# A change to a kernel

A Trainium2 kernel in raw Bass for eight cores. Each change is traced through the code before it is run; then its result is given, and at the end why.

## The inputs

From the reference program:

~~~python
kernel_name = 'mk_sandwich_d2_jaxref_1024_06e271'
~~~

The reference program's inputs, by name, type and shape, before any split over the cores:

~~~text
L0_attn_x: float32 [8, 2048, 1024]
L0_attn_W_qkv: float32 [1024, 3072]
L0_attn_b_qkv: float32 [3072]
L0_attn_W_vconv: float32 [1024, 3]
L0_ffn_W1: float32 [4096, 1024]
L0_ffn_b1: float32 [4096]
L0_ffn_W2: float32 [1024, 4096]
L0_ffn_b2: float32 [1024]
L1_attn_basis: float32 [1024, 256]
L1_attn_q_coeffs: float32 [256, 256]
L1_attn_k_coeffs: float32 [256, 256]
L1_attn_v_coeffs: float32 [256, 256]
L1_attn_o_coeffs: float32 [256, 256]
L1_attn_decay_logit: float32 []
L1_attn_out_scale: float32 []
L1_ffn_ln1_w: float32 [1024]
L1_ffn_ln1_b: float32 [1024]
L1_ffn_ln2_w: float32 [1024]
L1_ffn_ln2_b: float32 [1024]
L1_ffn_smha_sim: float32 [1024, 8]
L1_ffn_smha_gates: float32 [8]
L1_ffn_q_proj: float32 [8, 1024, 128]
L1_ffn_k_proj: float32 [8, 1024, 128]
L1_ffn_v_proj: float32 [8, 1024, 128]
L1_ffn_o_proj: float32 [8, 128, 1024]
L1_ffn_moe_sim: float32 [1024, 8]
L1_ffn_moe_gates: float32 [8]
L1_ffn_w1: float32 [8, 1024, 1024]
L1_ffn_w2: float32 [8, 1024, 1024]
~~~

## The kernel

This version passes the check below. Parts that the changes do not touch are left out, as marked.

~~~python
import numpy as np
from contextlib import ExitStack
import concourse.bass as bass
import concourse.mybir as mybir
from concourse.bass_utils import run_bass_kernel_spmd
F32 = mybir.dt.float32
BF16 = mybir.dt.bfloat16
AF = mybir.ActivationFunctionType
ALU = mybir.AluOpType
AX = mybir.AxisListType
T = 2048
D = 1024
NT = T // 128
ND = D // 128
EPS = 1e-5
REG1 = 40960
REG2 = 73728
REG3 = 106496
REG4 = 139264
REG5 = 172032
WS = 204800
INPUT_SPECS = [
# ... lines 23 to 53 left out
    def __init__(self, eng, sem):
        self.eng = eng
        self.sem = sem
        self.n = 0
    def link(self, ins):
        self.n += 1
        ins.then_inc(self.sem, 1)
        self.eng.wait_ge(self.sem, self.n)
def build():
    nc = bass.Bass("TRN2", target_bir_lowering=False)
    inp = {}
    for name, shape in INPUT_SPECS:
        inp[name] = nc.dram_tensor(name, shape, F32, kind="ExternalInput").ap()
    out = nc.dram_tensor("out", [T, D], F32, kind="ExternalOutput").ap()
    w1t_sc = nc.dram_tensor("w1t_sc", [4 * D, D], BF16, kind="Internal").ap()
    w2t_sc = nc.dram_tensor("w2t_sc", [D, 4 * D], BF16, kind="Internal").ap()
    x1_sc = nc.dram_tensor("x1_sc", [T, D], F32, kind="Internal").ap()
    x4_sc = nc.dram_tensor("x4_sc", [T, D], F32, kind="Internal").ap()
    def sem(name):
        return nc.alloc_semaphore(name)
    def sb(name, shape, dtype):
        return nc.alloc_sbuf_tensor(name, shape, dtype)
    def at(name, shape, dtype, offset):
        return nc.alloc_sbuf_tensor_at(name, shape, dtype, offset=offset)
    def ps(scope, name, shape, dtype):
        return scope.enter_context(nc.psum_tensor(name, shape, dtype))
    idbf = sb("idbf", [128, 128], BF16)
# ... lines 81 to 83 left out
    sm = sb("sm", [128, 16], F32)
    ssum = sb("ssum", [128, 2], F32)
    sq_scr = sb("sq_scr", [128, D], F32)
    bqkv_row = sb("bqkv_row", [1, 3 * D], BF16)
    wv_pp = sb("wv_pp", [128, 24], F32)
    asums = sb("asums", [128, 64], F32)
    taus = sb("taus", [128, 4], F32)
    tot_sb = sb("tot_sb", [1, 2], F32)
# ... lines 92 to 95 left out
    b1_pp = sb("b1_pp", [128, 32], F32)
# ... lines 97 to 104 left out
    sim_b = [sb("sim1_b", [128, 64], BF16), sb("sim2_b", [128, 64], BF16)]
# ... lines 106 to 114 left out
    idf32 = sb("idf32", [128, 128], F32)
# ... lines 116 to 119 left out
    a1ln = at("a1ln", [128, D], BF16, REG1 - 4096)
    tmd = at("tmd", [128, D], BF16, REG1 - 2048)
    b2_bc = at("b2_bc", [128, D], F32, REG1 - 4096)
    NSLOT, NSLOT1 = 6, 2
    tw = at("tw", [128, NSLOT * 1024], F32, REG1)
    tw1 = at("tw1", [128, NSLOT1 * 1024], F32, REG5)
    absd = at("absd", [128, 1024], BF16, REG5 + NSLOT1 * 4096)
    thr = at("thr", [128, 1024], F32, REG1 + 24576)
    wtb = [at("wtb%d" % k, [128, 1024], BF16, REG1 + 28672 + 2048 * k) for k in range(2)]
# ... lines 129 to 143 left out
    act_fm = at("act_fm", [128, ND * T], BF16, REG3)
    xt2 = at("xt2", [128, 2 * D], F32, WS)
    tmb = at("tmb", [128, D], BF16, WS + 16384)
    w1c = [at("w1c%d" % k, [128, 8 * 1024], BF16, (REG1, REG2)[k]) for k in range(2)]
    w2c = [at("w2c%d" % k, [128, 8 * 1024], BF16, (REG1, REG2)[k] + 16384) for k in range(2)]
    hf = [at("hf%d" % k, [128, 8 * 512], BF16, WS + 8192 * k) for k in range(2)]
    xr = [at("xr0", [128, D], F32, WS + 16384), sq_scr]
# ... lines 151 to 189 left out
        ps_b0 = ps(z, "ps_b0", [128, 4], F32)
# ... lines 191 to 198 left out
    with ExitStack() as z:
        ps_h = [ps(z, "ps_h%d" % k, [128, 1024], F32) for k in range(2)]
        ps_y = [ps(z, "ps_y%d" % k, [128, 512], F32) for k in range(4)]
# ... lines 202 to 227 left out
    s_fence = sem("fence")
# ... lines 229 to 231 left out
    s_abs = sem("abs_summed")
    s_t = [sem("p2_loaded%d" % k) for k in range(NSLOT)]
    s_wt = sem("ternary_made")
    s_ts = [sem("ternary_stored%d" % k) for k in range(2)]
    s_tsum, s_ttot, s_tscl, s_tbc = sem("tau_sums"), sem("tau_totals"), sem("tau_scaled"), sem("tau_bcast")
# ... lines 237 to 245 left out
        sem(n) for n in ("p_transposed", "p_evicted", "diag_made", "dw_made", "dw_transposed",
                         "dw_evicted", "av_psum", "av_evicted")]
    s_x2 = [sem("xt2_loaded%d" % k) for k in range(2)]
    s_x2add = sem("x2_added")
    s_rows, s_x1 = sem("ffn_biases"), sem("x1_stored")
    s_w1 = [sem("w1t_loaded%d" % k) for k in range(2)]
    s_w2 = [sem("w2t_loaded%d" % k) for k in range(2)]
    s_h, s_hev, s_y, s_yadd = sem("h_psum"), sem("h_gelu"), sem("y_psum"), sem("y_added")
    s_yst, s_yvar, s_yr, s_yb, s_xb, s_x2y = [
        sem(n) for n in ("y_half_stats", "y_var", "y_rstd", "y_shift", "x1_shifted", "x2_made")]
    s_xr = [sem("x1_loaded%d" % k) for k in range(2)]
    s_l1, s_sig, s_cl, s_lnd, s_cb2, s_bc = [
        sem(n) for n in ("l1_loaded", "sigmoids", "decay_clamped", "decay_log", "scal_psum", "scal_bcast")]
# ... lines 259 to 262 left out
        sem(n) for n in ("l1s_psum", "l1s_decayed", "l1s_transposed", "l1s_evicted", "l1r_psum",
                         "l1r_evicted", "l1o_psum", "l1o_evicted")]
    s_x4add, s_x4 = sem("x4_added"), sem("x4_stored")
    s_dcon, s_d0, s_nsq, s_npt, s_nmx, s_nr, s_nb, s_nbe, s_gb, s_d0d = [
        sem(n) for n in ("d_consts", "d_loaded", "sim_squares", "sim_norm_psum", "sim_norm_max", "sim_rnorm",
                         "sim_bcast_psum", "sim_bcast", "gate_bcast_psum", "gate_bcast")]
    s_gps, s_gev, s_gmx, s_grs, s_grelu, s_gexp2, s_grw, s_grt, s_grev = [
        sem(n) for n in ("gate_psum", "gate_evicted", "gate_max", "gate_rnorm", "gate_relu", "gate_exp",
                         "gate_rw", "gate_transposed", "gate_rw_evicted")]
    s_pq, s_bcp, s_bce, s_n1e, s_moa, s_moaev = [
        sem(n) for n in ("proj_loaded", "rw_bcast_psum", "rw_bcast", "n1e_made", "moa_psum", "moa_evicted")]
# ... lines 274 to 276 left out
        sem(n) for n in ("moe_i_psum", "moe_gelu", "moe_scaled", "moe_m_psum", "moe_added")]
# ... lines 278 to 288 left out
    b0_at = [[] for _ in range(NT)]
    todo = list(range(66))
    for i in range(NT):
        for _ in range(6 if i else 3):
            if todo:
                b0_at[i].append(todo.pop(0))
# ... lines 295 to 298 left out
    def outln_ap(i):
        return bass.AP(q_fm, 128 * i, [[ND * T, 128], [T, ND], [1, 128]])
    def sq_like(src):
        if len(src.ap) == 2:
            return sq_scr[:]
        return bass.AP(sq_scr, 0, [[D, 128], [128, ND], [1, 128]])
    def xrow(i):
        return X2[:, i * D:(i + 1) * D]
    def ln_stats_dve(v, ch, n, col, src, f=None):
        m, va, r = st(0, col), st(16, col), st(32, col)
        ax = AX.X if len(src.ap) == 2 else AX.XY
        ins = v.tensor_reduce(m, src, ax, ALU.add)
        if f is not None:
            ins = v.tensor_copy(st(48, col), f)
        ch.link(ins)
        v.wait_ge(s_sq, n + 1)
        v.tensor_reduce(va, sq_like(src), ax, ALU.add).then_inc(s_lnred, 1)
        v.wait_ge(s_lnred, n + 1)
        if f is not None:
            v.tensor_scalar(m, m, st(48, col), 1.0 / D, ALU.mult, ALU.mult)
            ch.link(v.tensor_mul(r, st(48, col), st(48, col)))
            ch.link(v.tensor_scalar(va, va, r, 1.0 / D, ALU.mult, ALU.mult))
        else:
            ch.link(v.tensor_scalar_mul(m, m, 1.0 / D))
            ch.link(v.tensor_scalar_mul(va, va, 1.0 / D))
        ch.link(v.tensor_mul(r, m, m))
        v.tensor_sub(va, va, r).then_inc(s_stat, 1)
    def ln_square_pool(g, n, src):
        if n > 0:
            g.wait_ge(s_lnred, n)
        g.tensor_tensor(sq_like(src), src, src, ALU.mult).then_inc(s_sq, 1)
    def rstd_act(s, ch, stats, c0, c1):
        s.wait_ge(s_stat, stats)
        ch.link(s.activation(lnst[:, 32 + c0:32 + c1], lnst[:, 16 + c0:16 + c1], AF.Ln, bias=eps_t[:, 0:1]))
        s.activation(lnst[:, 32 + c0:32 + c1], lnst[:, 32 + c0:32 + c1], AF.Exp, scale=-0.5).then_inc(s_rstd, 1)
    def st(base, col):
        return lnst[:, base + col:base + col + 1]
    def ln_apply_dve(v, ch, col, src, dst, scaled=False):
        m, r = st(0, col), st(32, col)
        ch.link(v.scalar_tensor_tensor(m, m, -1.0, r, ALU.mult, ALU.mult))
        if scaled:
            ch.link(v.tensor_mul(r, r, st(48, col)))
        return v.tensor_scalar(dst, src, r, m, ALU.mult, ALU.add)
    def transposes_pe(t, n, src, ps_t):
        t.wait_ge(s_app, n + 1)
        if n > 0:
            t.wait_ge(s_trev, n)
        for c in range(ND):
            ins = t.transpose(ps_t[:, c * 128:(c + 1) * 128], src[:, c * 128:(c + 1) * 128], idbf[:])
        ins.then_inc(s_tr, 1)
    def transposes_evict_dve(v, n, i, ps_t, dst):
        v.wait_ge(s_tr, n + 1)
        for c in range(ND):
            ins = v.tensor_copy(dst[:, c * T + i * 128:c * T + (i + 1) * 128], ps_t[:, c * 128:(c + 1) * 128])
        ins.then_inc(s_trev, 1)
    def ln_pass_dve(v, ch, ln0, rs, ap0, src_of, buf, ps_t, dst, with_stats=True):
        if with_stats:
            for i in range(NT):
                ln_stats_dve(v, ch, ln0 + i, i, src_of(i))
        v.wait_ge(s_rstd, rs + 1)
        for i in range(NT):
            if ap0 + i > 0:
                v.wait_ge(s_tr, ap0 + i)
            ln_apply_dve(v, ch, i, src_of(i), buf[:]).then_inc(s_app, 1)
            transposes_evict_dve(v, ap0 + i, i, ps_t, dst)
    def fence(eng, k):
        eng.drain().then_inc(s_fence, 1)
        eng.wait_ge(s_fence, 4 * k)
    def tensor_program(t):
# ... lines 368 to 403 left out
        def scores(i):
            W = 128 * (i + 1)
            for b in range(nblk[i]):
                w0, w1 = b * 512, min(W, b * 512 + 512)
                if i > 0 and b < nblk[i - 1]:
                    t.wait_ge(s_sev, cblk[i - 1] + b + 1)
                for kc in range(ND):
                    ins = t.matmul(ps_s[b][:, 0:w1 - w0], q_fm[:, kc * T + i * 128:kc * T + (i + 1) * 128],
                                   k_fm[:, kc * T + w0:kc * T + w1], start=(kc == 0), stop=(kc == ND - 1))
                ins.then_inc(s_sps, 1)
        scores(0)
        for i in range(NT):
            if i + 1 < NT:
                scores(i + 1)
            if i == 0:
# ... lines 419 to 421 left out
                t.wait_ge(s_tscl, 1)
                t.matmul(ps_b0[:, 2:4], ones_f[:], tot_sb[0:1, 0:2], start=True, stop=True).then_inc(s_tbc, 1)
            t.wait_ge(s_exp, i + 1)
            for bg in range(ngrp[i]):
# ... lines 426 to 451 left out
        for i in range(NT):
            transposes_pe(t, TR_B + i, tmb, ps_tr)
        fence(t, 5)
        def ffn_inner(n):
            c, g_ = n // 4, n % 4
            if g_ == 0:
                t.wait_ge(s_w1[c % 2], 128 * (c // 2 + 1))
            for ipr in range(4):
                k = 4 * n + ipr
                if k >= 2:
                    t.wait_ge(s_hev, 2 * (k - 1))
                for half in range(2):
                    ic = 2 * ipr + half
                    for dc in range(ND):
                        ins = t.matmul(ps_h[ipr % 2][:, half * 512:(half + 1) * 512],
                                       w1c[c % 2][:, dc * 1024 + ic * 128:dc * 1024 + (ic + 1) * 128],
                                       act_fm[:, dc * T + g_ * 512:dc * T + (g_ + 1) * 512],
                                       start=(dc == 0), stop=(dc == ND - 1))
                    ins.then_inc(s_h, 1)
        def ffn_outer(n):
            c, g_ = n // 4, n % 4
            if g_ == 0:
                t.wait_ge(s_w2[c % 2], 128 * (c // 2 + 1))
            t.wait_ge(s_hev, 8 * (n + 1))
            for u in range(4):
                for half in range(2):
                    k = 8 * n + 2 * u + half
                    if k >= 4:
                        t.wait_ge(s_yadd, k - 3)
                    for ic in range(ND):
                        ins = t.matmul(ps_y[k % 4][:], hf[n % 2][:, ic * 512 + u * 128:ic * 512 + (u + 1) * 128],
                                       w2c[c % 2][:, ic * 1024 + half * 512:ic * 1024 + (half + 1) * 512],
                                       start=(ic == 0), stop=(ic == ND - 1))
                    ins.then_inc(s_y, 1)
        ffn_inner(0)
        for n in range(1, 16):
            ffn_inner(n)
            ffn_outer(n - 1)
        ffn_outer(15)
        fence(t, 6)
        t.wait_ge(s_lnd, 1)
        t.matmul(ps_c0[:, 0:1], ones_f[:], scl[0:1, 3:4], start=True, stop=True)
        t.matmul(ps_c0[:, 1:2], ones_f[:], scl[0:1, 1:2], start=True, stop=True).then_inc(s_cb2, 1)
        t.wait_ge(s_l1, 144)
        for n in range(32):
# ... lines 497 to 501 left out
            else:
                x, c, h = (n - 16) // 4, (n - 16) // 2 % 2, n % 2
                src = cf_b[:, x * 512 + c * 256 + h * 128:x * 512 + c * 256 + (h + 1) * 128]
            t.transpose(ps_trC[:, 0:128], src, idbf[:]).then_inc(s_ctr, 1)
        t.wait_ge(s_ctev, 32)
        t.wait_ge(s_bc, 1)
# ... lines 508 to 631 left out
        for g_ in range(4):
# ... lines 633 to 653 left out
        for i in range(NT):
            W = 128 * (i + 1)
# ... lines 656 to 689 left out
        for g_ in range(4):
# ... lines 691 to 740 left out
    def vector_program(v):
        ch = Chain(v, s_dvc)
# ... lines 743 to 761 left out
        for c in range(ND):
# ... lines 763 to 766 left out
            v.scalar_tensor_tensor(cbuf[:, 0:T - 1], vc[:, 1:T], wv_pp[:, c * 3 + 2:c * 3 + 3],
                                   cbuf[:, 0:T - 1], ALU.mult, ALU.add).then_inc(s_cb, 1)
            for half in range(2):
                v.wait_ge(s_ct, 2 * c + half + 1)
# ... lines 771 to 776 left out
        for i in range(NT):
            W = 128 * (i + 1)
# ... lines 779 to 785 left out
            v.wait_ge(s_mask, i + 1)
            v.reduce_max(sm[:, 8:9], S_sb[:, 0:W], AX.X, negate=True).then_inc(s_max, 1)
            for k in b0_at[i]:
                if k == 0:
                    v.wait_ge(s_abs, 64)
                    v.tensor_reduce(sm[:, 9:10], asums[:, 0:32], AX.X, ALU.add)
                    v.tensor_reduce(sm[:, 10:11], asums[:, 32:64], AX.X, ALU.add).then_inc(s_tsum, 1)
                    v.wait_ge(s_ttot, 1)
                    ch.link(v.tensor_scalar_mul(tot_sb[0:1, 0:2], ps_b0[0:1, 0:2], 1.0 / (4096 * D)))
                    v.tensor_scalar(tot_sb[0:1, 0:2], tot_sb[0:1, 0:2], 1e-8, 0.5,
                                    ALU.max, ALU.mult).then_inc(s_tscl, 1)
                    v.wait_ge(s_tbc, 1)
                    v.tensor_copy(taus[:, 0:1], ps_b0[:, 2:3])
                    v.tensor_copy(taus[:, 2:3], ps_b0[:, 3:4])
                    v.tensor_scalar_mul(taus[:, 1:2], ps_b0[:, 2:3], -1.0)
                    ch.link(v.tensor_scalar_mul(taus[:, 3:4], ps_b0[:, 3:4], -1.0))
                elif k >= 2:
                    col = k - 2
                    m, slot = col // 32, col % NSLOT
                    twa = tw[:, slot * 1024:(slot + 1) * 1024]
                    v.wait_ge(s_t[slot], 16 * (col // NSLOT + 1))
                    if col > 0:
                        v.wait_ge(s_wt, col)
                    ch.link(v.tensor_scalar(thr[:], twa, taus[:, 2 * m + 1:2 * m + 2], 1.0, ALU.is_ge, ALU.subtract))
                    if col >= 2:
                        v.wait_ge(s_ts[col % 2], 16 * (col // 2))
                    v.scalar_tensor_tensor(wtb[col % 2][:], twa, taus[:, 2 * m:2 * m + 1], thr[:],
                                           ALU.is_gt, ALU.add).then_inc(s_wt, 1)
# ... lines 814 to 841 left out
        for i in range(NT):
            xa = xt2[:, (i % 2) * D:(i % 2 + 1) * D]
            v.wait_ge(s_x2[i % 2], 16 * (i // 2 + 1))
            v.tensor_add(xrow(i), xa, outln_ap(i)).then_inc(s_x2add, 1)
            v.wait_ge(s_x2add, i + 1)
            ln_stats_dve(v, ch, LN_B + i, i, xrow(i))
        ln_pass_dve(v, ch, LN_B, RS_B, AP_B, xrow, tmb, ps_tr, act_fm, with_stats=False)
        fence(v, 5)
        def y_shift(i):
            o = i % 2
            v.wait_ge(s_yr, i + 1)
            v.scalar_tensor_tensor(brs[:, 3 * o + 2:3 * o + 3], bmv[:, 2 * o:2 * o + 1], -1.0,
                                   brs[:, 3 * o + 1:3 * o + 2], ALU.mult, ALU.mult).then_inc(s_yb, 1)
        def x2_make(i):
            o = i % 2
            v.wait_ge(s_xb, i + 1)
            v.scalar_tensor_tensor(xrow(i), xrow(i), brs[:, 3 * o + 1:3 * o + 2], xr[o][:],
                                   ALU.mult, ALU.add).then_inc(s_x2y, 1)
        v.wait_ge(s_rows, 32)
        v.wait_ge(s_x1, 256)
        for n in range(16):
            c, g_ = n // 4, n % 4
            for u in range(4):
                i = g_ * 4 + u
                o = i % 2
                for half in range(2):
                    k = 8 * n + 2 * u + half
                    dd = X2[:, i * D + half * 512:i * D + (half + 1) * 512]
                    v.wait_ge(s_y, k + 1)
                    if c == 0:
                        v.tensor_add(dd, ps_y[k % 4][:], b2_bc[:, half * 512:(half + 1) * 512]).then_inc(s_yadd, 1)
                    else:
                        v.wait_ge(s_yadd, k - 31)
                        v.tensor_add(dd, dd, ps_y[k % 4][:]).then_inc(s_yadd, 1)
                if c == 3:
                    v.wait_ge(s_yadd, 8 * n + 2 * u + 2)
                    if i >= 2:
                        v.wait_ge(s_x2y, i - 1)
# ... lines 880 to 997 left out
        def affine(wcol):
            v.wait_ge(s_trev, 16 * (4 if wcol == 0 else 5))
            for c in range(ND):
                ch.link(v.tensor_scalar(act_fm[:, c * T:(c + 1) * T], act_fm[:, c * T:(c + 1) * T],
                                        lnw_pp[:, wcol * 8 + c:wcol * 8 + c + 1],
                                        lnw_pp[:, (wcol + 1) * 8 + c:(wcol + 1) * 8 + c + 1], ALU.mult, ALU.add))
# ... lines 1004 to 1038 left out
        for g_ in range(4):
# ... lines 1040 to 1059 left out
        for i in range(NT):
            W = 128 * (i + 1)
# ... lines 1062 to 1084 left out
        for g_ in range(4):
# ... lines 1086 to 1139 left out
    def scalar_program(s):
        ch = Chain(s, s_acc)
        def abs_sum(k):
            slot = k % NSLOT1
            s.wait_ge(s_u[slot], 16 * (k // NSLOT1 + 1))
            if k > 0:
                s.wait_ge(s_abs, k)
            s.activation(absd[:], tw1[:, slot * 1024:(slot + 1) * 1024], AF.Abs,
                         accum_out=asums[:, k:k + 1]).then_inc(s_abs, 1)
        s.wait_ge(s_vconst, 1)
        for k in range(32):
# ... lines 1151 to 1157 left out
        for i in range(NT):
            W = 128 * (i + 1)
# ... lines 1160 to 1167 left out
        rstd_act(s, ch, 48, 0, 16)
        for i in range(NT):
            s.dma_start(out=x1_sc[i * 128:(i + 1) * 128, :], in_=xrow(i)).then_inc(s_x1, 16)
        fence(s, 5)
        s.wait_ge(s_rows, 32)
        def x1_shift(i):
            o = i % 2
            s.wait_ge(s_xr[o], 16 * (i // 2 + 1))
            s.wait_ge(s_yb, i + 1)
            s.activation(xr[o][:], xr[o][:], AF.Identity, bias=brs[:, 3 * o + 2:3 * o + 3]).then_inc(s_xb, 1)
        for n in range(16):
            c, g_ = n // 4, n % 4
            if n >= 2:
                s.wait_ge(s_y, 8 * (n - 1))
            for ic in range(8):
                s.wait_ge(s_h, 8 * n + ic + 1)
                s.activation(hf[n % 2][:, ic * 512:(ic + 1) * 512],
                             ps_h[ic // 2 % 2][:, (ic % 2) * 512:(ic % 2 + 1) * 512], AF.Gelu,
                             bias=b1_pp[:, c * 8 + ic:c * 8 + ic + 1]).then_inc(s_hev, 1)
                if n >= 14 and ic % 2 == 1:
                    x1_shift(4 * (n - 14) + ic // 2)
        for i in range(8, 16):
# ... lines 1190 to 1214 left out
        def gating_act(mi):
            s.wait_ge(s_gmx, mi + 1)
            ch.link(s.activation(glst[:], glst[:], AF.Ln))
            s.activation(glst[:], glst[:], AF.Exp, scale=-0.5).then_inc(s_grs, 1)
            for i in range(NT):
                s.wait_ge(s_grelu, 16 * mi + i + 1)
                s.activation(t8b[:], lgb[:], AF.Exp).then_inc(s_gexp2, 1)
# ... lines 1222 to 1226 left out
        for i in range(NT):
            W = 128 * (i + 1)
# ... lines 1229 to 1242 left out
        for e in range(8):
            for g_ in range(4):
                for ipr in range(4):
# ... lines 1246 to 1248 left out
                    s.activation(scaled[:, ipr * 1024:(ipr + 1) * 1024], ps_i5[ipr % 2][:],
                                 AF.Gelu).then_inc(s_mg, 1)
                    ni += 1
        fence(s, 21)
        rstd_act(s, ch, 144, 0, 16)
    def gpsimd_program(g):
        ch = Chain(g, s_poc)
        g.dma_start(out=bqkv_row[:], in_=inp["L0_attn_b_qkv"]).then_inc(s_pro, 16)
        g.dma_start(out=wv_pp[:].rearrange("p (c k) -> p c k", k=3),
                    in_=inp["L0_attn_W_vconv"].rearrange("(c p) k -> p c k", p=128)).then_inc(s_pro, 16)
        ch.link(g.iota(idbf[:], [[1, 128]], base=0, channel_multiplier=-1, allow_small_or_imprecise_dtypes=True))
        ch.link(g.tensor_single_scalar(idbf[:], idbf[:], 0.0, ALU.is_equal))
        g.tensor_scalar_mul(nidbf[:], idbf[:], -1.0).then_inc(s_gid, 1)
        ch.link(g.memset(mhalf[:], -0.5))
        g.dma_start(out=b1_pp[:], in_=inp["L0_ffn_b1"].rearrange("one (c p) -> p (one c)", p=128),
                    allow_slow_non_contiguous=True).then_inc(s_rows, 16)
        g.dma_start(out=b2_bc[:], in_=inp["L0_ffn_b2"].broadcast_to([128, D])).then_inc(s_rows, 16)
        g.dma_start(out=xstage[:].rearrange("p (i d) -> p i d", i=NT),
                    in_=inp["L0_attn_x"].rearrange("(i p) d -> p i d", p=128)).then_inc(s_xa, 16)
        g.wait_ge(s_xa, 16)
        for i in range(NT):
# ... lines 1270 to 1280 left out
        W1s = w1t_sc.rearrange("(c p) d -> p c d", p=128)
        W2s = w2t_sc.rearrange("(c p) d -> p c d", p=128)
        for i in range(NT):
# ... lines 1284 to 1287 left out
            for k in b0_at[i]:
                if k >= 2:
                    col = k - 2
                    if col < 32:
                        dst = W1s[:, col:col + 1, :]
                    else:
                        c, h = (col - 32) // 4, (col - 32) % 4
                        dst = W2s[:, c:c + 1, h * 1024:(h + 1) * 1024]
                    g.wait_ge(s_wt, col + 1)
                    g.dma_start(out=dst, in_=wtb[col % 2][:].rearrange("p (c d) -> p c d", c=1)
                                ).then_inc(s_ts[col % 2], 16)
# ... lines 1299 to 1301 left out
        for i in range(NT):
            g.wait_ge(s_x2add, i + 1)
            ln_square_pool(g, LN_B + i, xrow(i))
        fence(g, 5)
        for i in range(NT):
# ... lines 1307 to 1311 left out
        fence(g, 6)
        g.dma_start(out=scl[0:1, 0:1], in_=inp["L1_attn_decay_logit"]).then_inc(s_l1, 16)
        g.dma_start(out=scl[0:1, 1:2], in_=inp["L1_attn_out_scale"]).then_inc(s_l1, 16)
        g.dma_start(out=g8s[0:1, 0:8], in_=inp["L1_ffn_smha_gates"]).then_inc(s_l1, 16)
        g.dma_start(out=g8s[0:1, 8:16], in_=inp["L1_ffn_moe_gates"]).then_inc(s_l1, 16)
        g.dma_start(out=basis_b[:].rearrange("p (c b) -> p c b", c=8),
                    in_=inp["L1_attn_basis"].rearrange("(c p) b -> p c b", p=128)).then_inc(s_l1, 16)
        for x, name in enumerate("qkvo"):
            g.dma_start(out=cf_b[:, x * 512:(x + 1) * 512].rearrange("p (c b) -> p c b", c=2),
                        in_=inp["L1_attn_%s_coeffs" % name].rearrange("(c p) b -> p c b", p=128)).then_inc(s_l1, 16)
        g.wait_ge(s_cwev, 26)
        g.iota(dio[:], [[1, 4096]], base=-1920, channel_multiplier=-1,
               allow_small_or_imprecise_dtypes=True).then_inc(s_gio, 1)
        fence(g, 7)
        for i in range(NT):
# ... lines 1327 to 1384 left out
    def sync_program(q):
        W1r = inp["L0_ffn_W1"].rearrange("(c p) d -> p c d", p=128)
        W2r = inp["L0_ffn_W2"].rearrange("(c p) d -> p c d", p=128)
        def wsrc(b):
            if b < 32:
                return W1r[:, b:b + 1, :]
            c, h = (b - 32) // 4, (b - 32) % 4
            return W2r[:, c:c + 1, h * 1024:(h + 1) * 1024]
        for k in range(64):
            slot = k % NSLOT1
            if k >= NSLOT1:
                q.wait_ge(s_abs, k - NSLOT1 + 1)
            q.dma_start(out=tw1[:, slot * 1024:(slot + 1) * 1024].rearrange("p (c d) -> p c d", c=1),
                        in_=wsrc(k)).then_inc(s_u[slot], 16)
        q.wait_ge(s_qev, 96)
        for k in range(64):
            slot = k % NSLOT
            if k >= NSLOT:
                q.wait_ge(s_wt, k - NSLOT + 1)
            q.dma_start(out=tw[:, slot * 1024:(slot + 1) * 1024].rearrange("p (c d) -> p c d", c=1),
                        in_=wsrc(k)).then_inc(s_t[slot], 16)
        q.wait_ge(s_fence, 16)
        for i in range(NT):
            if i >= 2:
                q.wait_ge(s_x2add, i - 1)
            q.dma_start(out=xt2[:, (i % 2) * D:(i % 2 + 1) * D],
                        in_=inp["L0_attn_x"][i * 128:(i + 1) * 128, :]).then_inc(s_x2[i % 2], 16)
        q.wait_ge(s_ts[0], 512)
        q.wait_ge(s_ts[1], 512)
        for c in range(4):
            if c == 1:
                q.wait_ge(s_fence, 20)
            if c >= 2:
                q.wait_ge(s_h, 32 * (c - 1))
            for dc in range(8):
                q.dma_start(out=w1c[c % 2][:, dc * 1024:(dc + 1) * 1024],
                            in_=w1t_sc[c * 1024:(c + 1) * 1024, dc * 128:(dc + 1) * 128],
                            transpose=True).then_inc(s_w1[c % 2], 16)
            if c >= 2:
                q.wait_ge(s_y, 32 * (c - 1))
            for ic in range(8):
                q.dma_start(out=w2c[c % 2][:, ic * 1024:(ic + 1) * 1024],
                            in_=w2t_sc[:, c * 1024 + ic * 128:c * 1024 + (ic + 1) * 128],
                            transpose=True).then_inc(s_w2[c % 2], 16)
        q.wait_ge(s_x1, 256)
        for i in range(NT):
            if i >= 2:
                q.wait_ge(s_x2y, i - 1)
            q.dma_start(out=xr[i % 2][:], in_=x1_sc[i * 128:(i + 1) * 128, :]).then_inc(s_xr[i % 2], 16)
        for i in range(NT):
            q.wait_ge(s_x4add, i + 1)
            q.dma_start(out=x4_sc[i * 128:(i + 1) * 128, :], in_=xrow(i)).then_inc(s_x4, 16)
        q.wait_ge(s_x4, 256)
        q.wait_ge(s_fence, 84)
        for i in range(NT):
            if i >= 2:
# ... lines 1441 to 1459 left out
def shard_inputs(inputs, core):
    m = {}
    for name, shape in INPUT_SPECS:
        v = np.asarray(inputs[name])
        if name == "L0_attn_x":
            v = np.ascontiguousarray(v[core])
        m[name] = np.ascontiguousarray(
            v.astype(np.float32, copy=False).reshape(shape))
    return m
def kernel(**inputs):
    nc = build()
    in_maps = [shard_inputs(inputs, c) for c in range(8)]
    res = run_bass_kernel_spmd(nc, in_maps, core_ids=list(range(8)))
    return np.stack([res.results[c]["out"] for c in range(8)], axis=0)
~~~

## The check

Each version is built for the chip and then run in the instruction-level simulator with its race detector on. The run must end, and the outputs must be finite and agree with the reference within bounds. A version can fail by a data race, a semaphore race, a deadlock, NaN or inf, wrong values, a read of memory that it has not written, or a refusal by the build. The simulator fills memory that was never written with NaN and refuses most reads of bytes that still belong to an earlier tile.

## Change 1, to the kernel above

~~~diff
--- before.py
+++ after.py
@@ -65,8 +65,6 @@
     for name, shape in INPUT_SPECS:
         inp[name] = nc.dram_tensor(name, shape, F32, kind="ExternalInput").ap()
     out = nc.dram_tensor("out", [T, D], F32, kind="ExternalOutput").ap()
-    w1t_sc = nc.dram_tensor("w1t_sc", [4 * D, D], BF16, kind="Internal").ap()
-    w2t_sc = nc.dram_tensor("w2t_sc", [D, 4 * D], BF16, kind="Internal").ap()
     x1_sc = nc.dram_tensor("x1_sc", [T, D], F32, kind="Internal").ap()
     x4_sc = nc.dram_tensor("x4_sc", [T, D], F32, kind="Internal").ap()
     def sem(name):
@@ -102,6 +100,7 @@
     g8s = sb("g8s", [1, 16], F32)
     lnd_pp = sb("lnd_pp", [128, 1], F32)
     osc_pp = sb("osc_pp", [128, 1], F32)
+    a1ln = sb("a1ln", [128, D], BF16)
     sim_b = [sb("sim1_b", [128, 64], BF16), sb("sim2_b", [128, 64], BF16)]
     simsq = sb("simsq", [128, 64], F32)
     rn_pp = sb("rn_pp", [128, 16], F32)
@@ -112,20 +111,18 @@
     t8b = sb("t8b", [128, 8], F32)
     mkb_ = sb("mkb_", [128, 24], F32)
     rw_t = sb("rw_t", [128, 8], BF16)
+    tmd = sb("tmd", [128, D], BF16)
     idf32 = sb("idf32", [128, 128], F32)
     sel8 = sb("sel8", [8, 8 * 128], BF16)
     nrm8 = sb("nrm8", [1, 16], F32)
     lgall = sb("lgall", [128, 128], F32)
     glst = sb("glst", [128, 16], F32)
-    a1ln = at("a1ln", [128, D], BF16, REG1 - 4096)
-    tmd = at("tmd", [128, D], BF16, REG1 - 2048)
-    b2_bc = at("b2_bc", [128, D], F32, REG1 - 4096)
-    NSLOT, NSLOT1 = 6, 2
-    tw = at("tw", [128, NSLOT * 1024], F32, REG1)
+    NSLOT, NSLOT1 = 3, 2
+    tw = at("tw", [128, NSLOT * 1024], F32, REG1 + 16384)
     tw1 = at("tw1", [128, NSLOT1 * 1024], F32, REG5)
     absd = at("absd", [128, 1024], BF16, REG5 + NSLOT1 * 4096)
-    thr = at("thr", [128, 1024], F32, REG1 + 24576)
-    wtb = [at("wtb%d" % k, [128, 1024], BF16, REG1 + 28672 + 2048 * k) for k in range(2)]
+    thr = at("thr", [128, 1024], BF16, REG1 + 28672)
+    wtb = [at("wtb%d" % k, [128, 1024], BF16, (REG1 + 30720, WS + 18432)[k]) for k in range(2)]
     q_fm = at("q_fm", [128, ND * T], BF16, REG2)
     k_fm = at("k_fm", [128, ND * T], BF16, REG3)
     v_fm = at("v_fm", [128, ND * T], BF16, REG4)
@@ -144,10 +141,11 @@
     act_fm = at("act_fm", [128, ND * T], BF16, REG3)
     xt2 = at("xt2", [128, 2 * D], F32, WS)
     tmb = at("tmb", [128, D], BF16, WS + 16384)
-    w1c = [at("w1c%d" % k, [128, 8 * 1024], BF16, (REG1, REG2)[k]) for k in range(2)]
-    w2c = [at("w2c%d" % k, [128, 8 * 1024], BF16, (REG1, REG2)[k] + 16384) for k in range(2)]
-    hf = [at("hf%d" % k, [128, 8 * 512], BF16, WS + 8192 * k) for k in range(2)]
-    xr = [at("xr0", [128, D], F32, WS + 16384), sq_scr]
+    w1c = [at("w1c%d" % k, [128, 8 * 512], BF16, (REG1, REG2)[k]) for k in range(2)]
+    w2c = [at("w2c%d" % k, [128, 4 * 1024], BF16, (REG1, REG2)[k] + 8192) for k in range(2)]
+    hf = [at("hf%d" % k, [128, 4 * 512], BF16, REG2 + 16384 + 4096 * k) for k in range(2)]
+    xr = [at("xr%d" % k, [128, D], F32, REG2 + 24576 + 4096 * k) for k in range(2)]
+    b2_bc = at("b2_bc", [128, D], F32, WS)
     basis_b = at("basis_b", [128, 8 * 256], BF16, REG1)
     cf_b = at("cf_b", [128, 4 * 2 * 256], BF16, REG1 + 4096)
     basisT = at("basisT", [128, 2 * 1024], BF16, REG1 + 8192)
@@ -197,8 +195,9 @@
             ps_at = ps(y, "ps_at", [128, 1024], BF16)
             ps_o = ps(y, "ps_o", [128, 1024], F32)
     with ExitStack() as z:
-        ps_h = [ps(z, "ps_h%d" % k, [128, 1024], F32) for k in range(2)]
-        ps_y = [ps(z, "ps_y%d" % k, [128, 512], F32) for k in range(4)]
+        ps_h = [ps(z, "ps_h%d" % k, [128, 512], F32) for k in range(4)]
+        ps_y = [ps(z, "ps_y%d" % k, [128, 512], F32) for k in range(3)]
+        ps_w = ps(z, "ps_w", [128, 1024], BF16)
     with ExitStack() as z:
         ps_c0 = ps(z, "ps_c0", [128, 1024], F32)
         ps_c1 = ps(z, "ps_c1", [128, 1024], F32)
@@ -231,8 +230,7 @@
     s_u = [sem("p1_loaded%d" % k) for k in range(NSLOT1)]
     s_abs = sem("abs_summed")
     s_t = [sem("p2_loaded%d" % k) for k in range(NSLOT)]
-    s_wt = sem("ternary_made")
-    s_ts = [sem("ternary_stored%d" % k) for k in range(2)]
+    s_wt, s_wtr, s_wev = sem("ternary_made"), sem("ternary_transposed"), sem("ternary_evicted")
     s_tsum, s_ttot, s_tscl, s_tbc = sem("tau_sums"), sem("tau_totals"), sem("tau_scaled"), sem("tau_bcast")
     s_sq, s_lnred, s_lnsrc = sem("ln_squares"), sem("ln_reduced"), sem("ln_source")
     s_stat, s_rstd = sem("ln_stats_done"), sem("ln_rstd")
@@ -248,8 +246,6 @@
     s_x2 = [sem("xt2_loaded%d" % k) for k in range(2)]
     s_x2add = sem("x2_added")
     s_rows, s_x1 = sem("ffn_biases"), sem("x1_stored")
-    s_w1 = [sem("w1t_loaded%d" % k) for k in range(2)]
-    s_w2 = [sem("w2t_loaded%d" % k) for k in range(2)]
     s_h, s_hev, s_y, s_yadd = sem("h_psum"), sem("h_gelu"), sem("y_psum"), sem("y_added")
     s_yst, s_yvar, s_yr, s_yb, s_xb, s_x2y = [
         sem(n) for n in ("y_half_stats", "y_var", "y_rstd", "y_shift", "x1_shifted", "x2_made")]
@@ -286,12 +282,6 @@
     c1blk = [sum(n1blk[:i]) for i in range(NT + 1)]
     n1grp = [(16 - 4 * (i // 4) + 7) // 8 for i in range(NT)]
     c1grp = [sum(n1grp[:i]) for i in range(NT + 1)]
-    b0_at = [[] for _ in range(NT)]
-    todo = list(range(66))
-    for i in range(NT):
-        for _ in range(6 if i else 3):
-            if todo:
-                b0_at[i].append(todo.pop(0))
     LN_A, LN_O, LN_B, LN_C, LN_C4, LN_X4, LN_1, LN_2, LN_F = [16 * k for k in range(9)]
     RS_A, RS_O, RS_B, RS_C, RS_C4, RS_X4, RS_1, RS_2, RS_F = 0, 1, 2, 3, 4, 6, 7, 8, 9
     TR_A, TR_B, TR_C, TR_1, TR_2 = [16 * k for k in range(5)]
@@ -304,6 +294,15 @@
         return bass.AP(sq_scr, 0, [[D, 128], [128, ND], [1, 128]])
     def xrow(i):
         return X2[:, i * D:(i + 1) * D]
+    def wt_dst(j):
+        c, r = j // 8, j % 8
+        if r < 4:
+            return bass.AP(w1c[c % 2], r * 128, [[4096, 128], [512, 8], [1, 128]])
+        return bass.AP(w2c[c % 2], (r - 4) * 256, [[4096, 128], [128, 2], [1024, 4], [1, 128]])
+    def wt_src(j):
+        if j % 8 < 4:
+            return ps_w[:]
+        return bass.AP(ps_w, 0, [[1024, 128], [512, 2], [128, 4], [1, 128]])
     def ln_stats_dve(v, ch, n, col, src, f=None):
         m, va, r = st(0, col), st(16, col), st(32, col)
         ax = AX.X if len(src.ap) == 2 else AX.XY
@@ -449,45 +448,53 @@
                 ins = t.matmul(ps_o[:, hs], B_sb[:], D_sb[:, hs], start=False, stop=True)
             ins.then_inc(s_o, 1)
         fence(t, 4)
+        def wt_transposes(j):
+            t.wait_ge(s_wt, j + 1)
+            if j > 0:
+                t.wait_ge(s_wev, j)
+            for b in range(8):
+                ins = t.transpose(ps_w[:, b * 128:(b + 1) * 128], wtb[j % 2][:, b * 128:(b + 1) * 128], idbf[:])
+            ins.then_inc(s_wtr, 1)
+        for j in range(8):
+            wt_transposes(j)
         for i in range(NT):
             transposes_pe(t, TR_B + i, tmb, ps_tr)
         fence(t, 5)
         def ffn_inner(n):
             c, g_ = n // 4, n % 4
             if g_ == 0:
-                t.wait_ge(s_w1[c % 2], 128 * (c // 2 + 1))
-            for ipr in range(4):
-                k = 4 * n + ipr
-                if k >= 2:
-                    t.wait_ge(s_hev, 2 * (k - 1))
-                for half in range(2):
-                    ic = 2 * ipr + half
-                    for dc in range(ND):
-                        ins = t.matmul(ps_h[ipr % 2][:, half * 512:(half + 1) * 512],
-                                       w1c[c % 2][:, dc * 1024 + ic * 128:dc * 1024 + (ic + 1) * 128],
-                                       act_fm[:, dc * T + g_ * 512:dc * T + (g_ + 1) * 512],
-                                       start=(dc == 0), stop=(dc == ND - 1))
-                    ins.then_inc(s_h, 1)
+                t.wait_ge(s_wev, 8 * c + 4)
+            for ic in range(4):
+                k = 4 * n + ic
+                if k >= 4:
+                    t.wait_ge(s_hev, k - 3)
+                for dc in range(ND):
+                    ins = t.matmul(ps_h[ic][:], w1c[c % 2][:, dc * 512 + ic * 128:dc * 512 + (ic + 1) * 128],
+                                   act_fm[:, dc * T + g_ * 512:dc * T + (g_ + 1) * 512],
+                                   start=(dc == 0), stop=(dc == ND - 1))
+                ins.then_inc(s_h, 1)
         def ffn_outer(n):
             c, g_ = n // 4, n % 4
             if g_ == 0:
-                t.wait_ge(s_w2[c % 2], 128 * (c // 2 + 1))
-            t.wait_ge(s_hev, 8 * (n + 1))
+                t.wait_ge(s_wev, 8 * c + 8)
+            t.wait_ge(s_hev, 4 * (n + 1))
             for u in range(4):
                 for half in range(2):
                     k = 8 * n + 2 * u + half
-                    if k >= 4:
-                        t.wait_ge(s_yadd, k - 3)
-                    for ic in range(ND):
-                        ins = t.matmul(ps_y[k % 4][:], hf[n % 2][:, ic * 512 + u * 128:ic * 512 + (u + 1) * 128],
+                    if k >= 3:
+                        t.wait_ge(s_yadd, k - 2)
+                    for ic in range(4):
+                        ins = t.matmul(ps_y[k % 3][:], hf[n % 2][:, ic * 512 + u * 128:ic * 512 + (u + 1) * 128],
                                        w2c[c % 2][:, ic * 1024 + half * 512:ic * 1024 + (half + 1) * 512],
-                                       start=(ic == 0), stop=(ic == ND - 1))
+                                       start=(ic == 0), stop=(ic == 3))
                     ins.then_inc(s_y, 1)
+                if u % 2 == 1 and n < 28:
+                    wt_transposes(8 + 2 * n + u // 2)
         ffn_inner(0)
-        for n in range(1, 16):
+        for n in range(1, 32):
             ffn_inner(n)
             ffn_outer(n - 1)
-        ffn_outer(15)
+        ffn_outer(31)
         fence(t, 6)
         t.wait_ge(s_lnd, 1)
         t.matmul(ps_c0[:, 0:1], ones_f[:], scl[0:1, 3:4], start=True, stop=True)
@@ -785,32 +792,19 @@
             v.wait_ge(s_sev, cblk[i + 1])
             v.wait_ge(s_mask, i + 1)
             v.reduce_max(sm[:, 8:9], S_sb[:, 0:W], AX.X, negate=True).then_inc(s_max, 1)
-            for k in b0_at[i]:
-                if k == 0:
-                    v.wait_ge(s_abs, 64)
-                    v.tensor_reduce(sm[:, 9:10], asums[:, 0:32], AX.X, ALU.add)
-                    v.tensor_reduce(sm[:, 10:11], asums[:, 32:64], AX.X, ALU.add).then_inc(s_tsum, 1)
-                    v.wait_ge(s_ttot, 1)
-                    ch.link(v.tensor_scalar_mul(tot_sb[0:1, 0:2], ps_b0[0:1, 0:2], 1.0 / (4096 * D)))
-                    v.tensor_scalar(tot_sb[0:1, 0:2], tot_sb[0:1, 0:2], 1e-8, 0.5,
-                                    ALU.max, ALU.mult).then_inc(s_tscl, 1)
-                    v.wait_ge(s_tbc, 1)
-                    v.tensor_copy(taus[:, 0:1], ps_b0[:, 2:3])
-                    v.tensor_copy(taus[:, 2:3], ps_b0[:, 3:4])
-                    v.tensor_scalar_mul(taus[:, 1:2], ps_b0[:, 2:3], -1.0)
-                    ch.link(v.tensor_scalar_mul(taus[:, 3:4], ps_b0[:, 3:4], -1.0))
-                elif k >= 2:
-                    col = k - 2
-                    m, slot = col // 32, col % NSLOT
-                    twa = tw[:, slot * 1024:(slot + 1) * 1024]
-                    v.wait_ge(s_t[slot], 16 * (col // NSLOT + 1))
-                    if col > 0:
-                        v.wait_ge(s_wt, col)
-                    ch.link(v.tensor_scalar(thr[:], twa, taus[:, 2 * m + 1:2 * m + 2], 1.0, ALU.is_ge, ALU.subtract))
-                    if col >= 2:
-                        v.wait_ge(s_ts[col % 2], 16 * (col // 2))
-                    v.scalar_tensor_tensor(wtb[col % 2][:], twa, taus[:, 2 * m:2 * m + 1], thr[:],
-                                           ALU.is_gt, ALU.add).then_inc(s_wt, 1)
+            if i == 0:
+                v.wait_ge(s_abs, 64)
+                v.tensor_reduce(sm[:, 9:10], asums[:, 0:32], AX.X, ALU.add)
+                v.tensor_reduce(sm[:, 10:11], asums[:, 32:64], AX.X, ALU.add).then_inc(s_tsum, 1)
+                v.wait_ge(s_ttot, 1)
+                ch.link(v.tensor_scalar_mul(tot_sb[0:1, 0:2], ps_b0[0:1, 0:2], 1.0 / (4096 * D)))
+                v.tensor_scalar(tot_sb[0:1, 0:2], tot_sb[0:1, 0:2], 1e-8, 0.5,
+                                ALU.max, ALU.mult).then_inc(s_tscl, 1)
+                v.wait_ge(s_tbc, 1)
+                v.tensor_copy(taus[:, 0:1], ps_b0[:, 2:3])
+                v.tensor_copy(taus[:, 2:3], ps_b0[:, 3:4])
+                v.tensor_scalar_mul(taus[:, 1:2], ps_b0[:, 2:3], -1.0)
+                ch.link(v.tensor_scalar_mul(taus[:, 3:4], ps_b0[:, 3:4], -1.0))
             for bg in range(ngrp[i]):
                 j0, j1 = bg * 8, min(i + 1, bg * 8 + 8)
                 v.wait_ge(s_at, cgrp[i] + bg + 1)
@@ -839,6 +833,19 @@
         for i in range(NT):
             ln_apply_dve(v, ch, i, outln_ap(i), outln_ap(i), scaled=True)
         fence(v, 4)
+        def ternary(j):
+            m, slot = (0 if j % 8 < 4 else 1), j % NSLOT
+            twa = tw[:, slot * 1024:(slot + 1) * 1024]
+            v.wait_ge(s_t[slot], 16 * (j // NSLOT + 1))
+            if j > 0:
+                v.wait_ge(s_wt, j)
+            ch.link(v.tensor_scalar(thr[:], twa, taus[:, 2 * m + 1:2 * m + 2], 1.0, ALU.is_ge, ALU.subtract))
+            if j >= 2:
+                v.wait_ge(s_wtr, j - 1)
+            v.scalar_tensor_tensor(wtb[j % 2][:], twa, taus[:, 2 * m:2 * m + 1], thr[:],
+                                   ALU.is_gt, ALU.add).then_inc(s_wt, 1)
+        for j in range(8):
+            ternary(j)
         for i in range(NT):
             xa = xt2[:, (i % 2) * D:(i % 2 + 1) * D]
             v.wait_ge(s_x2[i % 2], 16 * (i // 2 + 1))
@@ -859,7 +866,7 @@
                                    ALU.mult, ALU.add).then_inc(s_x2y, 1)
         v.wait_ge(s_rows, 32)
         v.wait_ge(s_x1, 256)
-        for n in range(16):
+        for n in range(32):
             c, g_ = n // 4, n % 4
             for u in range(4):
                 i = g_ * 4 + u
@@ -869,11 +876,13 @@
                     dd = X2[:, i * D + half * 512:i * D + (half + 1) * 512]
                     v.wait_ge(s_y, k + 1)
                     if c == 0:
-                        v.tensor_add(dd, ps_y[k % 4][:], b2_bc[:, half * 512:(half + 1) * 512]).then_inc(s_yadd, 1)
+                        v.tensor_add(dd, ps_y[k % 3][:], b2_bc[:, half * 512:(half + 1) * 512]).then_inc(s_yadd, 1)
                     else:
                         v.wait_ge(s_yadd, k - 31)
-                        v.tensor_add(dd, dd, ps_y[k % 4][:]).then_inc(s_yadd, 1)
-                if c == 3:
+                        v.tensor_add(dd, dd, ps_y[k % 3][:]).then_inc(s_yadd, 1)
+                if u % 2 == 0 and n < 28:
+                    ternary(8 + 2 * n + u // 2)
+                if c == 7:
                     v.wait_ge(s_yadd, 8 * n + 2 * u + 2)
                     if i >= 2:
                         v.wait_ge(s_x2y, i - 1)
@@ -1165,6 +1174,11 @@
                          accum_out=ssum[:, 0:1]).then_inc(s_exp, 1)
         rstd_act(s, ch, 32, 0, 16)
         fence(s, 4)
+        def wt_evict(j):
+            s.wait_ge(s_wtr, j + 1)
+            s.activation(wt_dst(j), wt_src(j), AF.Identity).then_inc(s_wev, 1)
+        for j in range(8):
+            wt_evict(j)
         rstd_act(s, ch, 48, 0, 16)
         for i in range(NT):
             s.dma_start(out=x1_sc[i * 128:(i + 1) * 128, :], in_=xrow(i)).then_inc(s_x1, 16)
@@ -1175,18 +1189,21 @@
             s.wait_ge(s_xr[o], 16 * (i // 2 + 1))
             s.wait_ge(s_yb, i + 1)
             s.activation(xr[o][:], xr[o][:], AF.Identity, bias=brs[:, 3 * o + 2:3 * o + 3]).then_inc(s_xb, 1)
-        for n in range(16):
+        for n in range(32):
             c, g_ = n // 4, n % 4
             if n >= 2:
                 s.wait_ge(s_y, 8 * (n - 1))
-            for ic in range(8):
-                s.wait_ge(s_h, 8 * n + ic + 1)
-                s.activation(hf[n % 2][:, ic * 512:(ic + 1) * 512],
-                             ps_h[ic // 2 % 2][:, (ic % 2) * 512:(ic % 2 + 1) * 512], AF.Gelu,
-                             bias=b1_pp[:, c * 8 + ic:c * 8 + ic + 1]).then_inc(s_hev, 1)
-                if n >= 14 and ic % 2 == 1:
-                    x1_shift(4 * (n - 14) + ic // 2)
-        for i in range(8, 16):
+            for ic in range(4):
+                s.wait_ge(s_h, 4 * n + ic + 1)
+                s.activation(hf[n % 2][:, ic * 512:(ic + 1) * 512], ps_h[ic][:], AF.Gelu,
+                             bias=b1_pp[:, c * 4 + ic:c * 4 + ic + 1]).then_inc(s_hev, 1)
+            if 1 <= n <= 28:
+                wt_evict(8 + 2 * (n - 1))
+                wt_evict(9 + 2 * (n - 1))
+            if n >= 29:
+                for u in range(4):
+                    x1_shift(4 * (n - 29) + u)
+        for i in range(12, 16):
             x1_shift(i)
         fence(s, 6)
         s.wait_ge(s_l1, 144)
@@ -1262,7 +1279,6 @@
         ch.link(g.memset(mhalf[:], -0.5))
         g.dma_start(out=b1_pp[:], in_=inp["L0_ffn_b1"].rearrange("one (c p) -> p (one c)", p=128),
                     allow_slow_non_contiguous=True).then_inc(s_rows, 16)
-        g.dma_start(out=b2_bc[:], in_=inp["L0_ffn_b2"].broadcast_to([128, D])).then_inc(s_rows, 16)
         g.dma_start(out=xstage[:].rearrange("p (i d) -> p i d", i=NT),
                     in_=inp["L0_attn_x"].rearrange("(i p) d -> p i d", p=128)).then_inc(s_xa, 16)
         g.wait_ge(s_xa, 16)
@@ -1278,31 +1294,26 @@
                         in_=Wq[:, :, grp * 512:(grp + 1) * 512]).then_inc(s_w[grp % 2], 16)
         fence(g, 2)
         fence(g, 3)
-        W1s = w1t_sc.rearrange("(c p) d -> p c d", p=128)
-        W2s = w2t_sc.rearrange("(c p) d -> p c d", p=128)
         for i in range(NT):
             g.wait_ge(s_sev, cblk[i + 1])
             blk = S_sb[:, i * 128:(i + 1) * 128]
             g.affine_select(blk, blk, [[-1, 128]], ALU.is_ge, -1e30, base=0,
                             channel_multiplier=1).then_inc(s_mask, 1)
-            for k in b0_at[i]:
-                if k >= 2:
-                    col = k - 2
-                    if col < 32:
-                        dst = W1s[:, col:col + 1, :]
-                    else:
-                        c, h = (col - 32) // 4, (col - 32) % 4
-                        dst = W2s[:, c:c + 1, h * 1024:(h + 1) * 1024]
-                    g.wait_ge(s_wt, col + 1)
-                    g.dma_start(out=dst, in_=wtb[col % 2][:].rearrange("p (c d) -> p c d", c=1)
-                                ).then_inc(s_ts[col % 2], 16)
             g.wait_ge(s_oev, i + 1)
             ln_square_pool(g, LN_O + i, outln_ap(i))
         fence(g, 4)
+        def x_load(i):
+            g.dma_start(out=xt2[:, (i % 2) * D:(i % 2 + 1) * D],
+                        in_=inp["L0_attn_x"][i * 128:(i + 1) * 128, :]).then_inc(s_x2[i % 2], 16)
+        x_load(0)
+        x_load(1)
         for i in range(NT):
             g.wait_ge(s_x2add, i + 1)
+            if i + 2 < NT:
+                x_load(i + 2)
             ln_square_pool(g, LN_B + i, xrow(i))
         fence(g, 5)
+        g.dma_start(out=b2_bc[:], in_=inp["L0_ffn_b2"].broadcast_to([128, D])).then_inc(s_rows, 16)
         for i in range(NT):
             o = i % 2
             g.wait_ge(s_yvar, i + 1)
@@ -1397,35 +1408,20 @@
             q.dma_start(out=tw1[:, slot * 1024:(slot + 1) * 1024].rearrange("p (c d) -> p c d", c=1),
                         in_=wsrc(k)).then_inc(s_u[slot], 16)
         q.wait_ge(s_qev, 96)
-        for k in range(64):
-            slot = k % NSLOT
-            if k >= NSLOT:
-                q.wait_ge(s_wt, k - NSLOT + 1)
-            q.dma_start(out=tw[:, slot * 1024:(slot + 1) * 1024].rearrange("p (c d) -> p c d", c=1),
-                        in_=wsrc(k)).then_inc(s_t[slot], 16)
-        q.wait_ge(s_fence, 16)
-        for i in range(NT):
-            if i >= 2:
-                q.wait_ge(s_x2add, i - 1)
-            q.dma_start(out=xt2[:, (i % 2) * D:(i % 2 + 1) * D],
-                        in_=inp["L0_attn_x"][i * 128:(i + 1) * 128, :]).then_inc(s_x2[i % 2], 16)
-        q.wait_ge(s_ts[0], 512)
-        q.wait_ge(s_ts[1], 512)
-        for c in range(4):
-            if c == 1:
-                q.wait_ge(s_fence, 20)
-            if c >= 2:
-                q.wait_ge(s_h, 32 * (c - 1))
-            for dc in range(8):
-                q.dma_start(out=w1c[c % 2][:, dc * 1024:(dc + 1) * 1024],
-                            in_=w1t_sc[c * 1024:(c + 1) * 1024, dc * 128:(dc + 1) * 128],
-                            transpose=True).then_inc(s_w1[c % 2], 16)
-            if c >= 2:
-                q.wait_ge(s_y, 32 * (c - 1))
-            for ic in range(8):
-                q.dma_start(out=w2c[c % 2][:, ic * 1024:(ic + 1) * 1024],
-                            in_=w2t_sc[:, c * 1024 + ic * 128:c * 1024 + (ic + 1) * 128],
-                            transpose=True).then_inc(s_w2[c % 2], 16)
+        def wt_load(j):
+            c, r = j // 8, j % 8
+            dst = tw[:, (j % NSLOT) * 1024:(j % NSLOT + 1) * 1024]
+            if r < 4:
+                f = (4 * c + r) * 128
+                q.dma_start(out=dst, in_=inp["L0_ffn_W1"][f:f + 128, :]).then_inc(s_t[j % NSLOT], 16)
+            else:
+                q.dma_start(out=dst.rearrange("p (two f) -> p two f", two=2),
+                            in_=inp["L0_ffn_W2"][(r - 4) * 256:(r - 3) * 256, c * 512:(c + 1) * 512].rearrange(
+                                "(two p) f -> p two f", p=128)).then_inc(s_t[j % NSLOT], 16)
+        for j in range(64):
+            if j >= NSLOT:
+                q.wait_ge(s_wt, j - NSLOT + 1)
+            wt_load(j)
         q.wait_ge(s_x1, 256)
         for i in range(NT):
             if i >= 2:
~~~

### Trace

1. The diff in order.
 - DRAM scratch `w1t_sc`/`w2t_sc` goes.
 - `a1ln` and `tmd` become bump allocations.
 - `tw` has 3 slots at REG1+16384. `thr` becomes BF16. `wtb` moves.
 - `w1c`/`w2c`/`hf`/`xr`/`b2_bc` are reshaped or moved.
 - PSUM: `ps_h` is 4 banks, `ps_y` 3, and `ps_w` is new.
 - `s_ts`, `s_w1` and `s_w2` go; `s_wtr` and `s_wev` come.
 - `b0_at` goes; `wt_dst`/`wt_src` come.
 - PE gains `wt_transposes`, DVE `ternary`, ACT `wt_evict`. The FFN runs 32 steps of 512 inner features.
 - GpSimd takes the `xt2` loads and a late `b2_bc` load. Sync gets `wt_load`.

2. Address map, in bytes.
 - REG1 (40960): `w1c[0]` +0..8192, `w2c[0]` ..16384, `tw` ..28672, `thr` ..30720, `wtb[0]` ..32768.
 - REG2: `w1c[1]` ..8192, `w2c[1]` ..16384, `hf` ..24576, `xr` ..32768.
 - WS: `xt2` and later `b2_bc` in ..8192, `tmb` 16384..18432, `wtb[1]` 18432..20480.
 - The top is 225280, as the old `xr0` had it. No two tensors live together overlap among the printed ones.
 - `a1ln`+`tmd` add 4096 bytes below REG1, where the old map reserved REG1-4096..REG1 for exactly them. The bump total cannot be formed from the printed lines.

3. Can the first `tw` loads hit earlier contents? They follow `q.wait_ge(s_qev, 96)`, as the old loads did. Slots 0 and 1 lie in bytes the old loads covered. Slot 2 is REG1+24576..28672, formerly `thr`, first written by DVE in the attention loop. Whether a tensor from the conv stage sits there is in lines left out; no printed line puts one there.

4. Weight layout. For W1, j=0..3 of chunk c loads rows `(4 * c + r) * 128`. Block b transposes to `ps_w[d, b*128+f]`, and the destination is dc*512 + r*128 + f, which the matmul reads as `dc * 512 + ic * 128`. For W2, `tw` holds [p, two*512+f]. Block b has two=b//4 and ic=b%4. The destination is (r-4)*256 + two*128 + ic*1024 + p, so column d=(r-4)*256+two*128+p under ic. At j=63, c=7, r=7: rows 768..1023, columns 3584..4095, in bounds. `b1_pp` column c*4+ic ends at 31. Values are right.

5. Operand legality. `wt_evict` for W1 pairs a [128,1024] source with a [128,8,128] destination. `tensor_add(xrow(i), xa, outln_ap(i))` already mixes these shapes with equal element counts. The W2 pair has three free dims on each side. The output is SBUF BF16 and the source is a BF16 PSUM read, which the Trainium skill's PSUM page allows for ScalarE at any dtype. `thr` holds only 0 or -1, exact in BF16. The transposes write BF16 PSUM from BF16 with unit step and even runs.

6. Handshake on `wtb`, `ps_w` and `tw`. `ternary(j)` waits `s_wtr` ≥ j-1, so transpose j-2 has left `wtb[j % 2]`. Transposing j waits `s_wt` ≥ j+1 and `s_wev` ≥ j, so eviction j-1 has emptied the bank. Load j waits `s_wt` ≥ j-2, so ternary j-3 has read the slot; this also keeps one load per `s_t` semaphore in flight. `s_t` count for j=63: slot 0, 16*22, which is 22 loads (0,3,..,63). `thr` is guarded by `s_wt` ≥ j. Consistent.

7. PSUM: could `ps_tr` share a bank with `ps_w`? Its allocation is left out. If it does, `transposes_pe(TR_B)` waits `s_app` 17, which follows `s_rstd` from `rstd_act(s, ch, 48, ...)`, placed after all eight evictions on ACT; the Trainium skill's TensorE page calls ACT strict FIFO. Later use comes after fence 5. The scope total is 4+3+1 = 8 banks, as before.

8. Interleaving, n=0: PE runs inner(0), inner(1), outer(0). After u=1 it transposes j=8, needing DVE's ternary(8) after its u=0 adds and `s_wev` 8, already met. After u=3, j=9 needs eviction 8, which ACT does after gelu(1), fed by inner(1). Middle n=13: j=34 needs `s_wev` 34, i.e. eviction 33, which ACT does at n'=13, after gelu(13), itself required by outer(13). j=35 needs eviction 34 at ACT n'=14, fed by inner(14), issued before outer(13). Last n=27 gives j=62, 63, evicted at ACT n=28. No cycle.

9. Chunk readiness. inner(4c) waits `s_wev` 8c+4; those evictions fall at ACT n' ≤ 4c-2, before inner(4c) is needed. outer(4c) waits 8c+8: j=8c+7 is transposed in outer(4c-1) and evicted after gelu(4c), fed by inner(4c). Reuse: evictions of r=0 into `w1c[(c+1)%2]` follow transposes in outer(4c), after inner(4c-1) on PE. r=4 follows outer(4c+2), after outer(4c-1). The skill states matmuls complete in program order, so `s_wtr` covers those reads.

10. `hf` and `ps_y`/`ps_h` reuse. gelu(n) waits `s_y` ≥ 8(n-1), so outer(n-2) is done. `ps_y[k % 3]` waits `s_yadd` ≥ k-2, meaning add k-3 is complete. `ps_h[ic]` waits `s_hev` ≥ k-3, the gelu of k-4. All exact. DVE's `s_yadd` ≥ k-31 still matches a row returning after 32 halves.

11. Tail. x1_shift(0..3) at ACT n=29 needs y_shift(3). The old code lagged two steps; now it is one. If DVE issues y_shift(3) one row late, it needs y of n=29: inner(30) needs gelu(29), issued before the shifts, and outer(29) needs `s_hev` 120, also met. So PE does not depend on ACT finishing the shifts. n=31 reaches shift 11, and 12..15 follow. The printed `xr` loads wait `s_x2y` i-1, compatible. Part of the DVE tail is left out.

12. Moved loads. `x_load(0)` and `x_load(1)` follow fence 4 on GpSimd, replacing `q.wait_ge(s_fence, 16)`. Load i+2 waits `s_x2add` i+1, so `xt2` is free. `b2_bc` overwrites `xt2` only after fence 5; DVE and ACT wait `s_rows` 32, which needs both DMAs. The `xr` loads write REG2 after `s_x1` 256; those stores were issued after `s_stat` 48, after all reads of `outln_ap`. `w1c[1]` and `hf` are written by ACT after fence 5.

13. Attention loop: the tau block under `if i == 0` was b0_at[0]'s k=0, at the same place. The removed `s_ts` waits guarded DRAM scratch that is gone.

14. Forecast: the counts close everywhere and no fault is found. The riskiest access is ACT's write of the next weight chunk into the buffer PE used last, closed by `s.wait_ge(s_wtr, j + 1)` with PE program order. Residual risk is the unseen owner of `tw` slot 2's bytes and the bump space. A pass is expected.

Verdict before the run: it passes the check (chance of passing: 83 in 100).

### Result

The version passed the check. It also gave the right result on a Trainium2 chip.

## Why change 1 passed

A near version deadlocked:

~~~text
DeadlockException: Deadlock detected!
simulate(): machine quiescent with 5 timeline(s) still parked — deadlock:
  Core 0: PE waits for DVE, DVE waits for ACT, ACT waits for PE.
  Core 0: PE is stuck at I-5543 (EventSemaphore, just before kernel.py:487): y_added (Sem157) is 228 and must be >= 229. DVE I-17292 (TensorTensor, kernel.py:882) would add 1, but comes 4 instructions after I-17288, where DVE is stuck; 27 more instructions would add to it.
[cut]
~~~

From that version to this one:

~~~diff
--- before.py
+++ after.py
@@ -1198,10 +1198,11 @@
                 s.activation(hf[n % 2][:, ic * 512:(ic + 1) * 512], ps_h[ic][:], AF.Gelu,
                              bias=b1_pp[:, c * 4 + ic:c * 4 + ic + 1]).then_inc(s_hev, 1)
-                if n >= 30:
-                    x1_shift(4 * (n - 30) + ic)
             if 1 <= n <= 28:
                 wt_evict(8 + 2 * (n - 1))
                 wt_evict(9 + 2 * (n - 1))
-        for i in range(8, 16):
+            if n >= 29:
+                for u in range(4):
+                    x1_shift(4 * (n - 29) + u)
+        for i in range(12, 16):
             x1_shift(i)
         fence(s, 6)
~~~

The riskiest place is the tail, where ACT's x1 shifts feed DVE's final adds. PE waits `s_yadd` ≥ k-2, since `ps_y` has three banks. For k=231, the last group of `ffn_outer(28)`, that is 229, the add for row 2's first half.

The near version issued `x1_shift(0)` only at n=30. ACT enters n=30 through `s.wait_ge(s_y, 8 * (n - 1))`, 232, which needs k=231 finished. The message has PE short at 228 of 229, DVE stuck four instructions before the missing add, and ACT waiting for PE. DVE's semaphore is not named; likely it is `v.wait_ge(s_xb, i + 1)` in `x2_make(0)`, as that wait, the update, two waits and the add fit the four-instruction gap.

Here `if n >= 29` issues the shifts after the n=29 gelus. Those need only `s_y` 224 and `ffn_inner(29)`, which PE issues before `ffn_outer(28)`. `s_xb` can rise, so the add follows.

The old kernel also lagged two steps, but with four banks: k=103 waited `s_yadd` 100, rows 0 and 1 only. The rule, that an increment must not stand behind a wait which itself needs that increment, comes from the code and the message.

The trace in hindsight. Step 11 reached the deciding place but closed it wrongly: "So PE does not depend on ACT finishing the shifts." PE does, through DVE: `s_yadd` 229 lies behind DVE's wait on ACT, likely `s_xb` 1. The step followed only `y_shift` and noted the lag falling from two steps to one without seeing that three banks require it. Its other counts hold, shift 11 at n=31 included.

Step 13 is also partly wrong: only sync's `s_ts` waits guarded the DRAM scratch. DVE's `v.wait_ge(s_ts[col % 2], 16 * (col // 2))` kept `wtb` from being rewritten before its store had read it, and `v.wait_ge(s_wtr, j - 1)` in `ternary` takes over that duty, as step 6 has it. Step 2's "for exactly them" leaves out the old `b2_bc`, which lay on the same 4096 bytes.

Steps 2, 3 and 7, and part of 11, rested on left-out lines. The pass settles the bump space and the owner of `tw` slot 2's bytes for the check; the correct chip result is separate evidence. Where `x2_make` is called remains unprinted.

To carry over. When a change cuts the number of PSUM banks a producer rotates through, recompute which consumer increment the last group waits for. Then follow that consumer's other waits through the third engine back to the producer.
